# A change to a kernel

A Trainium2 kernel in raw Bass. Each change is traced through the code before it is run; then its result is given, and at the end why.

## The inputs

From the reference program:

~~~python
kernel_name = 'mk_macaron_d1_jaxref_r4_95fe4b'
~~~

The reference program's inputs, by name, type and shape:

~~~text
L0_attn_x: float32 [8, 1024, 256]
L0_attn_ln_g: float32 [256]
L0_attn_ln_b: float32 [256]
L0_attn_Wq: float32 [256, 256]
L0_attn_bq: float32 [256]
L0_attn_Wk: float32 [256, 256]
L0_attn_bk: float32 [256]
L0_attn_Wv: float32 [256, 256]
L0_attn_bv: float32 [256]
L0_attn_Wp: float32 [256, 256]
L0_attn_Wo: float32 [256, 256]
L0_attn_bo: float32 [256]
L0_attn_u_bias: float32 [16, 16]
L0_attn_v_bias: float32 [16, 16]
L0_ffn_weight: float32 [256, 256]
L0_ffn_aux_weight1: float32 [256, 256]
L0_ffn_aux_weight2: float32 [256, 256]
L0_ffn_bias: float32 [256]
~~~

## The kernel

This version passes the check below. Parts that the changes do not touch are left out, as marked.

~~~python
from contextlib import ExitStack
import concourse.bass as bass
from concourse import mybir
F32 = mybir.dt.float32
ALU = mybir.AluOpType
ACT = mybir.ActivationFunctionType
P = 128
B, S, D, H = 8, 1024, 256, 16
DH = D // H
C = D // P
EPS = 1e-5
SCALE = DH ** -0.5
STRIP = 32
GAPS = 4
HALF = S // 2
TILES = S // P
UNITS = H * B
NT = UNITS * TILES
BODY = 2 * TILES
LEAD = 8
READ_LAG = 4
RING = 8
PITCH = S + 1
QUAD = 4
VW = 32
# ... lines 26 to 31 stand in the diff
def reused(eng, sem, value):
    if not isinstance(value, int) or value > 0:
        eng.wait_ge(sem, value)
        eng.nop(nofuse=True)
def over_rounds(eng, step):
    step(0, None)
    step(1, 0)
    with eng.Fori(2, B) as b:
        step(b, b - 1)
# ... lines 41 to 46 stand in the diff
        ins = eng.bn_stats(stats[:, t, :], src[:, t, :])
    ins.then_inc(s_stats, 1)
    at_once(eng, s_stats, at + 1)
    for t in range(GROUP):
        ins = eng.bn_aggr(moments[:, t, :], stats[:, t, :])
    ins.then_inc(s_moments, 1)
    eng.wait_ge(s_moments, at + 1)
    if twice:
        ins = eng.tensor_scalar(variance, moments[:, :, 1], 1.0 + EPS, EPS * EPS, ALU.mult, ALU.add)
    else:
        ins = eng.tensor_scalar(variance, moments[:, :, 1], EPS, None, ALU.add)
    ins.then_inc(s_variance, 1)
    eng.wait_ge(s_scale, at + 1)
    for t in range(GROUP):
        ins = eng.tensor_scalar(out[:, t, :], src[:, t, :], moments[:, t, 0:1], scale[:, t:t + 1],
                                ALU.subtract, ALU.mult)
    ins.then_inc(s_out, 1)
def inverse_root(pool, keep, variance, scale, sems, at):
    pool.wait_ge(sems[2], at + 1)
    pool.tensor_tensor(scale, variance, keep["minus_half"][:, :], ALU.pow).then_inc(sems[3], 1)
def turn_rows(eng, bank0, src, ident):
    for c in range(C):
        for t in range(GROUP):
            ins = eng.transpose(bank0[:, c, t * P:(t + 1) * P], src(t, c), ident[:, :])
    return ins
def rows_times(eng, banks, xT, w):
    for t in range(GROUP):
        for c in range(C):
            ins = eng.matmul(banks[:, t // 2, (t % 2) * D:(t % 2 + 1) * D],
                             xT[:, c, t * P:(t + 1) * P], w[:, c, :], start=(c == 0), stop=(c == C - 1))
    return ins
def setup_phase(nc, keep, a):
    with ExitStack() as ctx:
        def sb(name, shape, dt=F32):
            return ctx.enter_context(nc.sbuf_tensor("su_" + name, shape, dt))
        def sem(name):
            return ctx.enter_context(nc.semaphore("su_" + name))
        w_ffn, aux1, aux2, w_pos = (sb(n, [P, C, D]) for n in ("w_ffn", "aux1", "aux2", "w_pos"))
        pe_T = sb("pe_T", [P, C, S])
        turned = sb("turned", [P, 2, C, D])
        aux12 = sb("aux12", [P, C, D])
        ln_b_rep = sb("ln_b_rep", [P, C, P])
        cols = sb("cols", [P, 6, C])
        bv_row = sb("bv_row", [P, D])
        bq_k = sb("bq_k", [P, 2, C])
        pos = sb("pos", [P, C, S])
        zeros = sb("zeros", [P, 2 * TILES])
        ps = ctx.enter_context(nc.psum_tensor("su_ps", [P, 8, 512], F32))
        loaded, pe_step, act_step, dve_step, stored = (
            sem(n) for n in ("loaded", "pe_step", "act_step", "dve_step", "stored"))
# ... lines 97 to 117 left out
        def _(sp):
            with nc.allow_non_contiguous_dma(reason="vectors of 256 by feature, and the zero column"):
                for dst, src in loads:
                    sp.dma_start(dst, src).then_inc(loaded, 16)
# ... lines 122 to 130 left out
        def _(pe):
# ... lines 132 to 138 left out
            for c in range(C):
                for n in range(2):
                    for k in range(C):
                        ins = pe.matmul(ps[:, 4 + 2 * c + n, :], w_pos[:, k, c * P:(c + 1) * P],
                                        pe_T[:, k, n * 512:(n + 1) * 512], start=(k == 0), stop=(k == C - 1))
            ins.then_inc(pe_step, 1)
            pe.wait_ge(act_step, 1)
            for r in range(C):
                for k in range(C):
                    ins = pe.matmul(ps[:, 0, r * D:(r + 1) * D], turned[:, 1, k, r * P:(r + 1) * P],
                                    aux2[:, k, :], start=(k == 0), stop=(k == C - 1))
            ins.then_inc(pe_step, 1)
            pe.wait_ge(dve_step, 2)
            for k in range(C):
                pe.matmul(ps[:, 1, 0:D], ln_b_rep[:, k, :], keep["wv"][:, k, :], start=(k == 0), stop=(k == C - 1))
            for i, w in enumerate(("wq", "wk")):
                for c in range(C):
                    for k in range(C):
                        ins = pe.matmul(ps[:, 2, 2 * i + c:2 * i + c + 1], keep[w][:, k, c * P:(c + 1) * P],
                                        cols[:, LN_B, k:k + 1], start=(k == 0), stop=(k == C - 1))
            ins.then_inc(pe_step, 1)
            pe.wait_ge(act_step, 2)
            for r in range(C):
                for k in range(C):
                    ins = pe.matmul(ps[:, 3, r * D:(r + 1) * D], turned[:, 0, k, r * P:(r + 1) * P],
                                    aux12[:, k, :], start=(k == 0), stop=(k == C - 1))
            ins.then_inc(pe_step, 1)
        @block.scalar
        def _(act):
            act.wait_ge(pe_step, 1)
            act.activation(turned[:, :, :, :].rearrange("p k c n -> p (k c) n"), ps[:, 0:4, 0:D], ACT.Copy)\
                .then_inc(act_step, 1)
            act.wait_ge(pe_step, 3)
            act.activation(aux12[:, :, :].rearrange("p c n -> p (c n)"), ps[:, 0, :], ACT.Copy).then_inc(act_step, 1)
            act.wait_ge(pe_step, 5)
            act.activation(keep["w3"][:, :, :].rearrange("p c n -> p (c n)"), ps[:, 3, :], ACT.Copy)\
                .then_inc(act_step, 1)
        @block.vector
        def _(dve):
            dve.memset(keep["minus_half"][:, :], -0.5)
            dve.memset(zeros[:, :], 0.0).then_inc(dve_step, 1)
            dve.wait_ge(loaded, 16 * n_loads)
            for c in range(C):
                ins = dve.tensor_copy(ln_b_rep[:, c, :], cols[:, LN_B, c:c + 1].to_broadcast([P, P]))
            ins.then_inc(dve_step, 1)
            dve.wait_ge(pe_step, 4)
            dve.tensor_tensor(keep["bv"][:, :], ps[:, 1, 0:D], bv_row[:, :], ALU.add)
            dve.tensor_tensor(bq_k[:, :, :].rearrange("p i c -> p (i c)"), ps[:, 2, 0:4],
                              cols[:, BQ:BK + 1, :].rearrange("p i c -> p (i c)"), ALU.add).then_inc(dve_step, 1)
            dve.wait_ge(dve_step, 3)
            dve.tensor_tensor(keep["b_qk"][:, 0, :], bq_k[:, 0, :], cols[:, U, :], ALU.add)
            dve.tensor_tensor(keep["b_qk"][:, 1, :], bq_k[:, 0, :], cols[:, V, :], ALU.add)
            dve.tensor_copy(keep["b_qk"][:, 2, :], bq_k[:, 1, :]).then_inc(dve_step, 1)
            for w in ("wq", "wk", "wv"):
                for c in range(C):
                    ins = dve.tensor_scalar(keep[w][:, c, :], keep[w][:, c, :], cols[:, LN_G, c:c + 1], None, ALU.mult)
            ins.then_inc(dve_step, 1)
            dve.wait_ge(pe_step, 2)
            dve.tensor_copy(pos[:, :, :].rearrange("p c m -> p (c m)"),
# ... lines 198 to 375 stand in the diff
            return ctx.enter_context(nc.sbuf_tensor("at_" + name, shape, dt))
        def psum(name, shape):
            return ctx.enter_context(nc.psum_tensor("at_" + name, shape, F32))
        def sem(name):
            return ctx.enter_context(nc.semaphore("at_" + name))
        def sems(name, n):
            return [sem(f"{name}{k}") for k in range(n)]
        pos_out = sb("pos_out", [P, RING, S])
        pos_in = sb("pos_in", [P, RING, S])
        neg_max = sb("neg_max", [P, RING])
        prob = [sb(f"prob{k}", [P, TILES, QUAD * P]) for k in range(2)]
        left = [sb(f"left{k}", [P, S]) for k in range(2)]
        right = [sb(f"right{k}", [P, HALF]) for k in range(2)]
        v_in = [sb(f"v_in{k}", [P, P]) for k in range(2)]
        v_aug = [sb(f"v_aug{k}", [P, TILES, VW]) for k in range(2)]
        head_T = sb("head_T", [P, QUAD * P])
        inverse = sb("inverse", [P, QUAD])
        head = [sb(f"head{k}", [P, TILES * DH]) for k in range(2)]
        ps_pos, ps_con, ps_turn = (psum(n, [P, 2, 512]) for n in ("ps_pos", "ps_con", "ps_turn"))
        ps_pv, ps_head = psum("ps_pv", [P, 512]), psum("ps_head", [P, QUAD, P])
        written, read = sems("written", RING), sems("read", RING)
        qv_in, qk_in, vals_in, head_out = (sems(n, 2) for n in ("qv_in", "qk_in", "vals_in", "head_out"))
        (pos_mm, pos_copied, con_mm, scored, shifted, turned, exped, pv_mm, pv_copied, head_mm, inverted,
         normed, v_ready, cleared, blanked) = (
            sem(n) for n in ("pos_mm", "pos_copied", "con_mm", "scored", "shifted", "turned", "exped",
                             "pv_mm", "pv_copied", "head_mm", "inverted", "normed", "v_ready", "cleared", "blanked"))
        class Tile:
            def __init__(self, r, t):
                self.r, self.t = r, t
                self.unit_in_body, self.i = t // TILES, t % TILES
                self.slot, self.side = t % RING, self.unit_in_body % 2
            def count(self, each=1, add=0):
                return self.r * (BODY * each) + (self.t * each + add)
            def rounds(self, n, add=0):
                return self.r * (16 * BODY // n) + 16 * (self.t // n + add)
            def units(self, each=1, add=0):
                return self.r * (2 * each) + (self.unit_in_body * each + add)
            def quads(self, add=0):
                return self.r * (BODY // QUAD) + (self.t // QUAD + add)
            def real(self):
                return not isinstance(self.r, int) or 0 <= self.r * BODY + self.t < NT
            def past(self, n):
                return not isinstance(self.r, int) or self.r * BODY + self.t - n >= 0
            def head_batch(self):
                r = self.r + self.unit_in_body // 2
                return r // (B // 2), (r % (B // 2)) * 2 + self.side
        def rounds(eng, step):
            last = NT // BODY - 1
            for t in range(BODY):
                step(0, t)
            with eng.Fori(1, last) as r:
                for t in range(BODY):
                    step(r, t)
# ... lines 429 to 433 left out
        def _(sp):
# ... lines 435 to 437 left out
            def load_qv(u):
                if u.past(BODY):
                    at_once(sp, pos_mm, u.units(TILES, -TILES))
                h, _ = u.head_batch()
# ... lines 442 to 446 left out
            def load_qk(u):
# ... lines 448 to 455 left out
                sp.dma_start(v_in[u.side][:, :], a["values"][h * B + b, :, :]).then_inc(vals_in[u.side], 16)
            def write(w):
                at_once(sp, pos_copied, w.count(1, 1))
                dst = score_dram[w.side, w.i * P * PITCH:(w.i + 1) * P * PITCH]
                sp.dma_start(dst.rearrange("(g u c) -> u g c", g=GAPS, c=PITCH)[:, :, 1:], pos_out[:, w.slot, :])\
                    .then_inc(written[w.slot], 16)
            def read_back(t):
# ... lines 463 to 468 left out
                src = score_dram[t.side, (t.i * P + 1) * S:(t.i * P + 1 + P) * S]
# ... lines 470 to 476 left out
            def step(r, t):
                w = Tile(r, t + LEAD)
                if w.real():
                    if w.i == 0 and Tile(r, t + LEAD + TILES).real():
                        load_qv(Tile(r, t + LEAD + TILES))
                    write(w)
                back = Tile(r, t + LEAD - READ_LAG)
                if back.real():
                    read_back(back)
                if t % TILES == 1 and Tile(r, t - 1 + TILES).real():
                    load_qk(Tile(r, t - 1 + TILES))
                done = Tile(r, t - TILES)
                if t % TILES == 5 and done.real():
                    store_head(done)
# ... lines 491 to 499 left out
            for k in range(2):
                sp.wait_ge(head_out[k], 16 * UNITS // 2)
        @block.tensor
        def _(pe):
            def strips(t, first, banks, signal):
                for n in range(2):
                    rows = slice(first + STRIP * n, first + STRIP * (n + 1))
# ... lines 507 to 549 left out
            def step(r, t):
                if Tile(r, t).real():
                    content_room(Tile(r, t))
                if Tile(r, t + LEAD).real():
                    positional_room(Tile(r, t + LEAD))
                if Tile(r, t).real():
                    strips(Tile(r, t), 0, ps_con, con_mm)
                if Tile(r, t + LEAD).real():
                    strips(Tile(r, t + LEAD), 2 * STRIP, ps_pos, pos_mm)
                if t % QUAD == 1 and Tile(r, t - 5).real():
                    times_values(Tile(r, t - 5), 0)
                if t % QUAD == 2 and Tile(r, t - 6).real():
                    times_values(Tile(r, t - 6), 1)
                if t % QUAD == 0 and Tile(r, t - 8).real():
                    fold(Tile(r, t - 8))
                if Tile(r, t - 1).real():
                    turn(Tile(r, t - 1))
# ... lines 567 to 572 left out
        def _(act):
# ... lines 574 to 588 left out
            def step(r, t):
                if Tile(r, t + LEAD).real():
                    copy_positional(Tile(r, t + LEAD))
                if Tile(r, t - 1).real():
                    exponentials(Tile(r, t - 1))
# ... lines 594 to 597 left out
        def _(dve):
# ... lines 599 to 612 left out
            def normalise(t):
# ... lines 614 to 616 left out
                dve.reciprocal(inverse[:, :], ps_head[:, :, DH]).then_inc(inverted, 1)
# ... lines 618 to 621 left out
                dve.tensor_tensor(head[t.side][:, :].rearrange("p (t d) -> p t d", d=DH)[:, QUAD * q:QUAD * (q + 1), :],
                                  ps_head[:, :, 0:DH], inverse[:, :].unsqueeze(2).to_broadcast([P, QUAD, DH]),
                                  ALU.mult).then_inc(normed, 1)
            def step(r, t):
                if Tile(r, t).real():
                    total(Tile(r, t))
                if t % QUAD == 3 and Tile(r, t - 7).real():
                    copy_products(Tile(r, t - 7))
                if t % QUAD == 0 and Tile(r, t - 8).real():
                    normalise(Tile(r, t - 8))
            rounds(dve, step)
        @block.gpsimd
        def _(pool):
            def less_maximum(t):
                at_once(pool, scored, t.count(1, 1))
                pool.tensor_scalar(pos_in[:, t.slot, :], pos_in[:, t.slot, :], -1.0, neg_max[:, t.slot:t.slot + 1],
                                   ALU.mult, ALU.add).then_inc(shifted, 1)
            def copy_values(t):
                pool.wait_ge(vals_in[t.side], t.r * 16 + 16 * (t.unit_in_body // 2 + 1))
                if t.past(BODY):
                    pool.wait_ge(pv_mm, t.units(2, -2))
                pool.nop(nofuse=True)
                pool.tensor_copy(v_aug[t.side][:, :, 0:DH], v_in[t.side][:, :].rearrange("p (j d) -> p j d", d=DH))\
                    .then_inc(v_ready, 1)
            def step(r, t):
                if Tile(r, t).real():
                    less_maximum(Tile(r, t))
                    if t % TILES == 0:
                        copy_values(Tile(r, t))
# ... lines 651 to 659 left out
def closing_phase(nc, keep, a):
    with ExitStack() as ctx:
        def pair(name, shape, dt=F32):
            return [ctx.enter_context(nc.sbuf_tensor(f"cl_{name}{k}", shape, dt)) for k in range(2)]
        def sem(name):
            return ctx.enter_context(nc.semaphore("cl_" + name))
        heads = pair("heads", [P, H, GROUP * DH])
        x1_bo, x2, z, act_in, out, by_row = (
            pair(n, [P, GROUP, D]) for n in ("x1_bo", "x2", "z", "act_in", "out", "by_row"))
        head_T, zT = pair("head_T", [P, C, ROWS]), pair("zT", [P, C, ROWS])
        stats, moments = pair("stats", [P, GROUP, 6]), pair("moments", [P, GROUP, 2])
        scale, variance = pair("scale", [P, GROUP]), pair("variance", [P, GROUP])
        ps = [ctx.enter_context(nc.psum_tensor(f"cl_ps{k}", [P, 4, 512], F32)) for k in range(2)]
        heads_in, x1_in, out_done = ([sem(f"{n}{k}") for k in range(2)] for n in ("heads_in", "x1_in", "out_done"))
        ln = [sem("ln_" + n) for n in ("stats", "moments", "variance", "scale", "out")]
        regrouped, turned1, headT, proj, x2_ready, turned2, zT_ready, ffn, biased, tanhed, out_ready = (
            sem(n) for n in ("regrouped", "turned1", "headT", "proj", "x2_ready", "turned2", "zT_ready", "ffn", "biased",
                             "tanhed", "out_ready"))
        x1_rows = a["x1"].rearrange("(g t p) d -> p g t d", p=P, t=GROUP)
# ... lines 679 to 682 left out
        def _(sp):
# ... lines 684 to 686 left out
            def load_x1(b, k):
                sp.dma_start(x1_bo[k][:, :, :], x1_rows[:, b * 2 + k, :, :]).then_inc(x1_in[k], 16)
            def step(b, c):
                if b is not None:
                    for k in range(2):
                        if c is not None:
                            sp.wait_ge(regrouped, b * 2 + (k - 1))
                        load_heads(b, k)
                    for k in range(2):
                        if c is not None:
                            sp.wait_ge(x2_ready, b * 2 + (k - 1))
                        load_x1(b, k)
                if c is not None:
                    for k in range(2):
                        sp.wait_ge(out_ready, c * 2 + (k + 1))
                        sp.dma_start(out_rows[:, c * 2 + k, :, :], out[k][:, :, :]).then_inc(out_done[k], 16)
            over_rounds(sp, step)
            for k in range(2):
                sp.wait_ge(out_done[k], 16 * B)
        @block.tensor
        def _(pe):
            def step(b, c):
                if c is not None:
                    for k in range(2):
                        pe.wait_ge(ln[4], c * 2 + (k + 1))
                        turn_rows(pe, ps[k], lambda t, f: z[k][:, t, f * P:(f + 1) * P], keep["ident"])\
                            .then_inc(turned2, 1)
                    for k in range(2):
                        pe.wait_ge(zT_ready, c * 2 + (k + 1))
                        rows_times(pe, ps[k][:, 2:4, :], zT[k], keep["w3"]).then_inc(ffn, 1)
                if b is not None:
                    for k in range(2):
                        pe.wait_ge(regrouped, b * 2 + (k + 1))
                        turn_rows(pe, ps[k], lambda t, f: by_row[k][:, t, f * P:(f + 1) * P], keep["ident"])\
                            .then_inc(turned1, 1)
                    for k in range(2):
                        pe.wait_ge(headT, b * 2 + (k + 1))
                        if c is not None:
                            pe.wait_ge(biased, c * 2 + (k + 1))
                        rows_times(pe, ps[k][:, 2:4, :], head_T[k], keep["wo"]).then_inc(proj, 1)
            over_rounds(pe, step)
        @block.scalar
        def _(act):
            def step(b, c):
                if c is not None:
                    for k in range(2):
                        act.wait_ge(turned2, c * 2 + (k + 1))
                        act.activation(zT[k][:, :, :], ps[k][:, 0:2, :], ACT.Copy).then_inc(zT_ready, 1)
                if b is not None:
                    for k in range(2):
                        act.wait_ge(heads_in[k], b * 16 + 16)
                        reused(act, turned1, b * 2)
                        act.activation(by_row[k][:, :, :].rearrange("p t (h d) -> p t h d", d=DH),
                                       heads[k][:, :, :].rearrange("p h (t d) -> p t h d", d=DH), ACT.Copy)\
                            .then_inc(regrouped, 1)
                    for k in range(2):
                        act.wait_ge(turned1, b * 2 + (k + 1))
                        act.activation(head_T[k][:, :, :], ps[k][:, 0:2, :], ACT.Copy).then_inc(headT, 1)
                if c is not None:
                    for k in range(2):
                        act.wait_ge(biased, c * 2 + (k + 1))
                        act.activation(act_in[k][:, :, :], act_in[k][:, :, :], ACT.Tanh).then_inc(tanhed, 1)
            over_rounds(act, step)
        @block.vector
        def _(dve):
            def step(b, c):
                if c is not None:
                    for k in range(2):
                        dve.wait_ge(ffn, c * 2 + (k + 1))
                        dve.tensor_tensor(act_in[k][:, :, :],
                                          ps[k][:, 2:4, :].rearrange("p a (t d) -> p (a t) d", d=D),
                                          broadcast_groups(keep["b_ffn"][:, :]), ALU.add).then_inc(biased, 1)
                    for k in range(2):
                        dve.wait_ge(tanhed, c * 2 + (k + 1))
# ... lines 761 to 765 left out
                if b is not None:
                    for k in range(2):
# ... lines 768 to 771 left out
                        dve.tensor_tensor(x2[k][:, :, :], ps[k][:, 2:4, :].rearrange("p a (t d) -> p (a t) d", d=D),
                                          x1_bo[k][:, :, :], ALU.add).then_inc(x2_ready, 1)
# ... lines 774 to 778 left out
        def _(pool):
            def step(b, c):
                if b is not None:
                    for k in range(2):
                        inverse_root(pool, keep, variance[k][:, :], scale[k][:, :], ln, b * 2 + k)
            over_rounds(pool, step)
def macaron_layer(nc, a):
    def scratch(name, shape, dt=F32):
# ... lines 787 to 793 left out
    with ExitStack() as ctx:
        def sb(name, shape, dt=F32):
            return ctx.enter_context(nc.sbuf_tensor("keep_" + name, shape, dt))
        keep = {n: sb(n, [P, C, D]) for n in ("wq", "wk", "wv", "wo", "w3")}
        keep |= {n: sb(n, [P, D]) for n in ("b_ffn", "bo", "bv")}
        keep["b_qk"] = sb("b_qk", [P, 3, C])
        keep["minus_half"] = sb("minus_half", [P, GROUP])
        keep["ident"] = sb("ident", [P, P])
# ... lines 802 to 833 left out
~~~

## The check

Each version is built for the chip and then run in the instruction-level simulator with its race detector on. The run must end, and the outputs must be finite and agree with the reference within bounds. A version can fail by a data race, a semaphore race, a deadlock, NaN or inf, wrong values, a read of memory that it has not written, or a refusal by the build. The simulator fills memory that was never written with NaN and refuses most reads of bytes that still belong to an earlier tile. The race detector takes semaphore waits and drains, with what follows from them, as order. Queue order serves between TensorE's matmuls and transposes, except in the row-tile case below; on another engine it does not order a compute instruction's write after an earlier compute instruction's read, whatever the distance. It also counts as data races, when nothing orders them, two engines on one PSUM bank and 32-partition quadrant, reads included; two matmuls from different row tiles of one tiling mode into one bank and quadrant; and two Pool instructions in which different Q7 cores both read or both write the same 16 partitions, the cores being counted from each operand's start partition. A wait on an engine's compute instruction covers its earlier compute instructions. Most reads of SBUF or PSUM bytes last written under another tensor's name are refused, padding included.

## Change 1, to the kernel above

~~~diff
--- before.py
+++ after.py
@@ -26,6 +26,7 @@
 GROUP = 4
 ROWS = GROUP * P
 GROUPS = B * S // ROWS
+X_RING = 5
 def at_once(eng, sem, value):
     eng.wait_ge(sem, value)
     eng.nop(nofuse=True)
@@ -41,6 +42,19 @@
     step(None, B - 1)
 def broadcast_groups(row, n=GROUP):
     return row.unsqueeze(1).to_broadcast([P, n, D])
+def row_stats(eng, src, stats):
+    for t in range(GROUP):
+        ins = eng.bn_stats(stats[:, t, :], src[:, t, :])
+    return ins
+def row_moments(eng, stats, moments):
+    for t in range(GROUP):
+        ins = eng.bn_aggr(moments[:, t, :], stats[:, t, :])
+    return ins
+def normal_rows(eng, src, moments, scale, out):
+    for t in range(GROUP):
+        ins = eng.tensor_scalar(out[:, t, :], src[:, t, :], moments[:, t, 0:1], scale[:, t:t + 1],
+                                ALU.subtract, ALU.mult)
+    return ins
 def layer_norm(eng, src, stats, moments, variance, scale, sems, at, out, twice):
     s_stats, s_moments, s_variance, s_scale, s_out = sems
     for t in range(GROUP):
@@ -198,178 +212,226 @@
                             ps[:, 4:8, :].rearrange("p b m -> p (b m)")).then_inc(dve_step, 1)
 def dense_phase(nc, keep, a):
     with ExitStack() as ctx:
-        def pair(name, shape, dt=F32):
-            return [ctx.enter_context(nc.sbuf_tensor(f"de_{name}{k}", shape, dt)) for k in range(2)]
+        def ring(n, name, shape, dt=F32):
+            return [ctx.enter_context(nc.sbuf_tensor(f"de_{name}{k}", shape, dt)) for k in range(n)]
         def sem(name):
             return ctx.enter_context(nc.semaphore("de_" + name))
-        x, x1, x1_bo, z1, z2, act_in = (
-            pair(n, [P, GROUP, D]) for n in ("x", "x1", "x1_bo", "z1", "z2", "act_in"))
-        z1T, z2T = pair("z1T", [P, C, ROWS]), pair("z2T", [P, C, ROWS])
+        def sems(n, name):
+            return [sem(f"{name}{k}") for k in range(n)]
+        x = ring(X_RING, "x", [P, GROUP, D])
+        x1, x1_bo, z1, z2, act_in = (ring(2, n, [P, GROUP, D]) for n in ("x1", "x1_bo", "z1", "z2", "act_in"))
+        z1T, z2T = ring(2, "z1T", [P, C, ROWS]), ring(2, "z2T", [P, C, ROWS])
         (stats1, moments1, variance1, scale1), (stats2, moments2, variance2, scale2) = (
-            (pair(f"stats{n}_", [P, GROUP, 6]), pair(f"moments{n}_", [P, GROUP, 2]),
-             pair(f"variance{n}_", [P, GROUP]), pair(f"scale{n}_", [P, GROUP])) for n in (1, 2))
-        qk = pair("qk", [P, 3, C, ROWS])
-        values = ctx.enter_context(nc.sbuf_tensor("de_values", [P, UNITS * P], F32))
-        ps = [ctx.enter_context(nc.psum_tensor(f"de_ps{k}", [P, 4, 512], F32)) for k in range(2)]
-        x_in = [sem(f"x_in{k}") for k in range(2)]
-        x1_out = [sem(f"x1_out{k}") for k in range(2)]
-        qk_out = [sem(f"qk_out{k}") for k in range(2)]
-        ln1 = [sem("ln1_" + n) for n in ("stats", "moments", "variance", "scale", "out")]
-        ln2 = [sem("ln2_" + n) for n in ("stats", "moments", "variance", "scale", "out")]
+            (ring(2, f"stats{n}_", [P, GROUP, 6]), ring(2, f"moments{n}_", [P, GROUP, 2]),
+             ring(2, f"variance{n}_", [P, GROUP]), ring(2, f"scale{n}_", [P, GROUP])) for n in (1, 2))
+        qk = ring(2, "qk", [P, 3, C, ROWS])
+        values = ring(2, "values", [P, H * P])
+        ps_a, ps_b = (ctx.enter_context(nc.psum_tensor(f"de_ps_{n}", [P, 2, 512], F32)) for n in ("a", "b"))
+        ps_qk = ctx.enter_context(nc.psum_tensor("de_ps_qk", [P, 4, 512], F32))
+        x_in, x1_out, qk_out, v_out = sems(X_RING, "x_in"), sems(2, "x1_out"), sems(2, "qk_out"), sems(2, "v_out")
+        stats1_ready, moments1_ready, variance1_ready, scale1_ready, z1_ready = (
+            sem(n + "1_ready") for n in ("stats", "moments", "variance", "scale", "z"))
+        stats2_ready, moments2_ready, variance2_ready, scale2_ready, z2_ready = (
+            sem(n + "2_ready") for n in ("stats", "moments", "variance", "scale", "z"))
         (turned1, zT1, ffn, biased, tanhed, x1_ready, x1_bo_ready, turned2, zT2, qk_mm, q_copied, k_copied,
-         v_mm, v_copied, v_out) = (
+         v_mm, v_copied) = (
             sem(n) for n in ("turned1", "zT1", "ffn", "biased", "tanhed", "x1_ready", "x1_bo_ready", "turned2",
-                             "zT2", "qk_mm", "q_copied", "k_copied", "v_mm", "v_copied", "v_out"))
+                             "zT2", "qk_mm", "q_copied", "k_copied", "v_mm", "v_copied"))
         rows = a["L0_attn_x"].rearrange("b (g t p) d -> p (b g) t d", p=P, t=GROUP)
         x1_rows = a["x1"].rearrange("(g t p) d -> p g t d", p=P, t=GROUP)
-        half = S // ROWS
+        value_rows = a["values"].rearrange("(h b) p n -> b p h n", b=B)
         block = ctx.enter_context(nc.Block())
+        def real(g):
+            return 0 <= g < GROUPS
+        steps = range(-4, GROUPS + 1)
         @block.sync
         def _(sp):
-            def load(b, k):
-                sp.dma_start(x[k][:, :, :], rows[:, b * half + k, :, :]).then_inc(x_in[k], 16)
-            def step(b, c):
-                if b is not None:
-                    for k in range(2):
-                        if not isinstance(b, int) or b > 0:
-                            sp.wait_ge(x1_ready, b * 2 + (k - 1))
-                        load(b, k)
-                    for k in range(2):
-                        sp.wait_ge(x1_bo_ready, b * 2 + (k + 1))
-                        sp.dma_start(x1_rows[:, b * 2 + k, :, :], x1_bo[k][:, :, :]).then_inc(x1_out[k], 16)
-                if c is not None:
-                    for k in range(2):
-                        for o, copied in enumerate((q_copied, q_copied, k_copied)):
-                            sp.wait_ge(copied, c * 2 + (k + 1))
-                            dst = a["qk_rows"][o, c, :, k * ROWS:(k + 1) * ROWS]
-                            sp.dma_start(dst.rearrange("(c p) s -> p c s", p=P), qk[k][:, o, :, :])\
-                                .then_inc(qk_out[k], 16)
-            over_rounds(sp, step)
-            sp.wait_ge(v_copied, GROUPS)
-            sp.dma_start(a["values"].rearrange("u p n -> p u n"),
-                         values[:, :].rearrange("p (u n) -> p u n", n=P)).then_inc(v_out, 16)
+            def load(g):
+                sp.dma_start(x[g % X_RING][:, :, :], rows[:, g, :, :]).then_inc(x_in[g % X_RING], 16)
+            for g in range(X_RING):
+                load(g)
+            for g in steps:
+                if real(g - 1) and g % 2 == 0:
+                    b = (g - 1) // 2
+                    sp.wait_ge(v_copied, g)
+                    sp.dma_start(value_rows[b], values[b % 2][:, :].rearrange("p (h n) -> p h n", n=P))\
+                        .then_inc(v_out[b % 2], 16)
+                if real(g - 1):
+                    b, k = (g - 1) // 2, (g - 1) % 2
+                    for o, copied in ((2, k_copied), (0, q_copied), (1, q_copied)):
+                        sp.wait_ge(copied, g)
+                        dst = a["qk_rows"][o, b, :, k * ROWS:(k + 1) * ROWS]
+                        sp.dma_start(dst.rearrange("(c p) s -> p c s", p=P), qk[k][:, o, :, :])\
+                            .then_inc(qk_out[k], 16)
+                if real(g + 2):
+                    sp.wait_ge(x1_bo_ready, g + 3)
+                    sp.dma_start(x1_rows[:, g + 2, :, :], x1_bo[g % 2][:, :, :]).then_inc(x1_out[g % 2], 16)
+                    if real(g + 2 + X_RING):
+                        sp.wait_ge(x1_ready, g + 3)
+                        load(g + 2 + X_RING)
             for k in range(2):
-                sp.wait_ge(x1_out[k], 16 * B)
-                sp.wait_ge(qk_out[k], 16 * 3 * B)
-            sp.wait_ge(v_out, 16)
+                sp.wait_ge(x1_out[k], 16 * GROUPS // 2)
+                sp.wait_ge(qk_out[k], 16 * 3 * GROUPS // 2)
+                sp.wait_ge(v_out[k], 16 * B // 2)
         @block.tensor
         def _(pe):
-            def step(b, c):
-                if c is not None:
-                    for k in range(2):
-                        pe.wait_ge(ln2[4], c * 2 + (k + 1))
-                        reused(pe, v_copied, c * 2)
-                        turn_rows(pe, ps[k], lambda t, f: z2[k][:, t, f * P:(f + 1) * P], keep["ident"])\
-                            .then_inc(turned2, 1)
-                if b is not None:
-                    for k in range(2):
-                        pe.wait_ge(ln1[4], b * 2 + (k + 1))
-                        if c is not None:
-                            reused(pe, k_copied, c * 2)
-                        turn_rows(pe, ps[k][:, 2:4, :], lambda t, f: z1[k][:, t, f * P:(f + 1) * P], keep["ident"])\
-                            .then_inc(turned1, 1)
-                    for k in range(2):
-                        pe.wait_ge(zT1, b * 2 + (k + 1))
-                        rows_times(pe, ps[k][:, 2:4, :], z1T[k], keep["w3"]).then_inc(ffn, 1)
-                if c is not None:
-                    for k in range(2):
-                        pe.wait_ge(zT2, c * 2 + (k + 1))
-                        if b is not None:
-                            pe.wait_ge(biased, b * 2 + (k + 1))
-                        for i, w in enumerate(("wq", "wk")):
-                            for f in range(C):
-                                for kk in range(C):
-                                    ins = pe.matmul(ps[k][:, 2 * i + f, :], keep[w][:, kk, f * P:(f + 1) * P],
-                                                    z2T[k][:, kk, :], start=(kk == 0), stop=(kk == C - 1))
-                        ins.then_inc(qk_mm, 1)
-                    for k in range(2):
-                        pe.wait_ge(q_copied, c * 2 + (k + 1))
-                        rows_times(pe, ps[k][:, 0:2, :], z2T[k], keep["wv"]).then_inc(v_mm, 1)
-            over_rounds(pe, step)
+            for g in steps:
+                if real(g + 3):
+                    pe.wait_ge(z1_ready, g + 4)
+                    if real(g - 2):
+                        pe.wait_ge(v_copied, g - 1)
+                    turn_rows(pe, ps_a, lambda t, f: z1[(g + 3) % 2][:, t, f * P:(f + 1) * P], keep["ident"])\
+                        .then_inc(turned1, 1)
+                if real(g + 2):
+                    pe.wait_ge(zT1, g + 3)
+                    if real(g):
+                        pe.wait_ge(zT2, g + 1)
+                    elif real(g + 1):
+                        pe.wait_ge(biased, g + 2)
+                    rows_times(pe, ps_b, z1T[g % 2], keep["w3"]).then_inc(ffn, 1)
+                if real(g - 1):
+                    if real(g + 3):
+                        pe.wait_ge(zT1, g + 4)
+                    elif real(g - 2):
+                        pe.wait_ge(v_copied, g - 1)
+                    rows_times(pe, ps_a, z2T[(g - 1) % 2], keep["wv"]).then_inc(v_mm, 1)
+                if real(g + 1):
+                    pe.wait_ge(z2_ready, g + 2)
+                    if real(g + 2):
+                        pe.wait_ge(biased, g + 3)
+                    else:
+                        pe.wait_ge(zT2, g + 1)
+                    turn_rows(pe, ps_b, lambda t, f: z2[(g + 1) % 2][:, t, f * P:(f + 1) * P], keep["ident"])\
+                        .then_inc(turned2, 1)
+                if real(g):
+                    pe.wait_ge(zT2, g + 1)
+                    if real(g - 1):
+                        pe.wait_ge(q_copied, g)
+                        pe.wait_ge(k_copied, g)
+                    for i, w in enumerate(("wq", "wk")):
+                        for f in range(C):
+                            for kk in range(C):
+                                ins = pe.matmul(ps_qk[:, 2 * i + f, :], keep[w][:, kk, f * P:(f + 1) * P],
+                                                z2T[g % 2][:, kk, :], start=(kk == 0), stop=(kk == C - 1))
+                    ins.then_inc(qk_mm, 1)
         @block.scalar
         def _(act):
-            def step(b, c):
-                if c is not None:
-                    for k in range(2):
-                        act.wait_ge(turned2, c * 2 + (k + 1))
-                        reused(act, v_mm, c * 2)
-                        act.activation(z2T[k][:, :, :], ps[k][:, 0:2, :], ACT.Copy).then_inc(zT2, 1)
-                if b is not None:
-                    for k in range(2):
-                        act.wait_ge(turned1, b * 2 + (k + 1))
-                        reused(act, ffn, b * 2)
-                        act.activation(z1T[k][:, :, :], ps[k][:, 2:4, :], ACT.Copy).then_inc(zT1, 1)
-                    for k in range(2):
-                        act.wait_ge(biased, b * 2 + (k + 1))
-                        act.activation(act_in[k][:, :, :], act_in[k][:, :, :], ACT.Tanh).then_inc(tanhed, 1)
-                if c is not None:
-                    for k in range(2):
-                        act.wait_ge(qk_mm, c * 2 + (k + 1))
-                        reused(act, qk_out[k], c * 16 * 3)
-                        for o in range(2):
-                            for f in range(C):
-                                ins = act.activation(
-                                    qk[k][:, o, f, :].rearrange("p (t u g) -> p t g u", u=P // GAPS, g=GAPS),
-                                    ps[k][:, f, :].rearrange("p (t g u) -> p t g u", u=P // GAPS, g=GAPS),
-                                    ACT.Identity, bias=keep["b_qk"][:, o, f:f + 1])
-                        ins.then_inc(q_copied, 1)
-            over_rounds(act, step)
+            for g in steps:
+                if real(g + 3):
+                    act.wait_ge(turned1, g + 4)
+                    if real(g + 1):
+                        act.wait_ge(ffn, g + 2)
+                    act.activation(z1T[(g + 3) % 2][:, :, :], ps_a[:, :, :], ACT.Copy).then_inc(zT1, 1)
+                if real(g - 1):
+                    k = (g - 1) % 2
+                    act.wait_ge(qk_mm, g)
+                    if g > 2:
+                        act.wait_ge(qk_out[k], 16 * 3 * ((g - 1) // 2))
+                    for o in range(2):
+                        for f in range(C):
+                            ins = act.activation(
+                                qk[k][:, o, f, :].rearrange("p (t u g) -> p t g u", u=P // GAPS, g=GAPS),
+                                ps_qk[:, f, :].rearrange("p (t g u) -> p t g u", u=P // GAPS, g=GAPS),
+                                ACT.Identity, bias=keep["b_qk"][:, o, f:f + 1])
+                    ins.then_inc(q_copied, 1)
+                if real(g + 2):
+                    act.wait_ge(biased, g + 3)
+                    act.activation(act_in[g % 2][:, :, :], act_in[g % 2][:, :, :], ACT.Tanh).then_inc(tanhed, 1)
+                if real(g + 1):
+                    act.wait_ge(turned2, g + 2)
+                    if real(g - 1):
+                        act.wait_ge(v_mm, g)
+                    act.activation(z2T[(g + 1) % 2][:, :, :], ps_b[:, :, :], ACT.Copy).then_inc(zT2, 1)
         @block.vector
         def _(dve):
-            def step(b, c):
-                if b is not None:
-                    for k in range(2):
-                        dve.wait_ge(x_in[k], b * 16 + 16)
-                        reused(dve, turned1, b * 2)
-                        layer_norm(dve, x[k], stats1[k], moments1[k], variance1[k][:, :], scale1[k][:, :], ln1,
-                                   b * 2 + k, z1[k], False)
-                    for k in range(2):
-                        dve.wait_ge(ffn, b * 2 + (k + 1))
-                        dve.tensor_tensor(act_in[k][:, :, :],
-                                          ps[k][:, 2:4, :].rearrange("p a (t d) -> p (a t) d", d=D),
-                                          broadcast_groups(keep["b_ffn"][:, :]), ALU.add).then_inc(biased, 1)
-                    for k in range(2):
-                        g = b * 2 + k
-                        dve.wait_ge(tanhed, g + 1)
-                        reused(dve, x1_bo_ready, b * 2)
-                        dve.scalar_tensor_tensor(x1[k][:, :, :].rearrange("p t d -> p (t d)"),
-                                                 act_in[k][:, :, :].rearrange("p t d -> p (t d)"), 0.5,
-                                                 x[k][:, :, :].rearrange("p t d -> p (t d)"), ALU.mult, ALU.add)\
-                            .then_inc(x1_ready, 1)
-                        dve.wait_ge(x1_ready, g + 1)
-                        reused(dve, turned2, b * 2)
-                        layer_norm(dve, x1[k], stats2[k], moments2[k], variance2[k][:, :], scale2[k][:, :], ln2, g,
-                                   z2[k], True)
-                if c is not None:
-                    for k in range(2):
-                        dve.wait_ge(qk_mm, c * 2 + (k + 1))
-                        reused(dve, qk_out[k], c * 16 * 3)
-                        for f in range(C):
-                            ins = dve.tensor_scalar(qk[k][:, 2, f, :], ps[k][:, 2 + f, :], keep["b_qk"][:, 2, f:f + 1],
-                                                    None, ALU.add)
-                        ins.then_inc(k_copied, 1)
-                    for k in range(2):
-                        dve.wait_ge(v_mm, c * 2 + (k + 1))
-                        dst = values[:, :].rearrange("p (h bt d) -> p bt h d", h=H, d=DH)
-                        dve.tensor_tensor(dst[:, bass.ds(c * TILES + k * GROUP, GROUP), :, :],
-                                          ps[k][:, 0:2, :].rearrange("p a (t h d) -> p (a t) h d", h=H, d=DH),
-                                          broadcast_groups(keep["bv"][:, :]).rearrange("p t (h d) -> p t h d", d=DH),
-                                          ALU.add).then_inc(v_copied, 1)
-            over_rounds(dve, step)
+            def copy_keys(g):
+                k = g % 2
+                dve.wait_ge(qk_mm, g + 1)
+                if g > 1:
+                    dve.wait_ge(qk_out[k], 16 * 3 * (g // 2))
+                for f in range(C):
+                    ins = dve.tensor_scalar(qk[k][:, 2, f, :], ps_qk[:, 2 + f, :], keep["b_qk"][:, 2, f:f + 1], None,
+                                            ALU.add)
+                ins.then_inc(k_copied, 1)
+            def statistics1(g):
+                dve.wait_ge(x_in[g % X_RING], 16 * (g // X_RING + 1))
+                row_stats(dve, x[g % X_RING], stats1[g % 2]).then_inc(stats1_ready, 1)
+                at_once(dve, stats1_ready, g + 1)
+                row_moments(dve, stats1[g % 2], moments1[g % 2]).then_inc(moments1_ready, 1)
+                dve.wait_ge(moments1_ready, g + 1)
+                dve.tensor_scalar(variance1[g % 2][:, :], moments1[g % 2][:, :, 1], EPS, None, ALU.add)\
+                    .then_inc(variance1_ready, 1)
+            def normalise1(g):
+                dve.wait_ge(scale1_ready, g + 1)
+                if real(g - 2):
+                    dve.wait_ge(turned1, g - 1)
+                normal_rows(dve, x[g % X_RING], moments1[g % 2], scale1[g % 2], z1[g % 2]).then_inc(z1_ready, 1)
+            def add_bias(g):
+                dve.wait_ge(ffn, g + 1)
+                dve.tensor_tensor(act_in[g % 2][:, :, :], ps_b[:, :, :].rearrange("p a (t d) -> p (a t) d", d=D),
+                                  broadcast_groups(keep["b_ffn"][:, :]), ALU.add).then_inc(biased, 1)
+            def residual(g):
+                dve.wait_ge(tanhed, g + 1)
+                dve.scalar_tensor_tensor(x1[g % 2][:, :, :].rearrange("p t d -> p (t d)"),
+                                         act_in[g % 2][:, :, :].rearrange("p t d -> p (t d)"), 0.5,
+                                         x[g % X_RING][:, :, :].rearrange("p t d -> p (t d)"), ALU.mult, ALU.add)\
+                    .then_inc(x1_ready, 1)
+            def copy_values(g):
+                b, k = g // 2, g % 2
+                dve.wait_ge(v_mm, g + 1)
+                if b > 1:
+                    dve.wait_ge(v_out[b % 2], 16 * (b // 2))
+                dst = values[b % 2][:, :].rearrange("p (h t d) -> p t h d", h=H, d=DH)
+                dve.tensor_tensor(dst[:, k * GROUP:(k + 1) * GROUP, :, :],
+                                  ps_a[:, :, :].rearrange("p a (t h d) -> p (a t) h d", h=H, d=DH),
+                                  broadcast_groups(keep["bv"][:, :]).rearrange("p t (h d) -> p t h d", d=DH),
+                                  ALU.add).then_inc(v_copied, 1)
+            def statistics2(g):
+                dve.wait_ge(x1_ready, g + 1)
+                row_stats(dve, x1[g % 2], stats2[g % 2]).then_inc(stats2_ready, 1)
+                at_once(dve, stats2_ready, g + 1)
+                row_moments(dve, stats2[g % 2], moments2[g % 2]).then_inc(moments2_ready, 1)
+                dve.wait_ge(moments2_ready, g + 1)
+                dve.tensor_scalar(variance2[g % 2][:, :], moments2[g % 2][:, :, 1], 1.0 + EPS, EPS * EPS, ALU.mult,
+                                  ALU.add).then_inc(variance2_ready, 1)
+            def add_bo(g):
+                if g > 1:
+                    dve.wait_ge(x1_out[g % 2], 16 * (g // 2))
+                dve.tensor_tensor(x1_bo[g % 2][:, :, :], x1[g % 2][:, :, :], broadcast_groups(keep["bo"][:, :]),
+                                  ALU.add).then_inc(x1_bo_ready, 1)
+            def normalise2(g):
+                dve.wait_ge(scale2_ready, g + 1)
+                if real(g - 2):
+                    dve.wait_ge(turned2, g - 1)
+                normal_rows(dve, x1[g % 2], moments2[g % 2], scale2[g % 2], z2[g % 2]).then_inc(z2_ready, 1)
+            for g in steps:
+                if real(g - 1):
+                    copy_keys(g - 1)
+                if real(g + 4):
+                    statistics1(g + 4)
+                if real(g + 2):
+                    add_bias(g + 2)
+                if real(g + 4):
+                    normalise1(g + 4)
+                if real(g + 2):
+                    residual(g + 2)
+                if real(g - 1):
+                    copy_values(g - 1)
+                if real(g + 2):
+                    statistics2(g + 2)
+                    add_bo(g + 2)
+                    normalise2(g + 2)
         @block.gpsimd
         def _(pool):
-            def step(b, c):
-                if b is not None:
-                    for k in range(2):
-                        inverse_root(pool, keep, variance1[k][:, :], scale1[k][:, :], ln1, b * 2 + k)
-                    for k in range(2):
-                        inverse_root(pool, keep, variance2[k][:, :], scale2[k][:, :], ln2, b * 2 + k)
-                    for k in range(2):
-                        pool.wait_ge(x1_ready, b * 2 + (k + 1))
-                        reused(pool, x1_out[k], b * 16)
-                        pool.tensor_tensor(x1_bo[k][:, :, :], x1[k][:, :, :], broadcast_groups(keep["bo"][:, :]),
-                                           ALU.add).then_inc(x1_bo_ready, 1)
-            over_rounds(pool, step)
+            for g in steps:
+                if real(g + 4):
+                    pool.wait_ge(variance1_ready, g + 5)
+                    pool.tensor_tensor(scale1[g % 2][:, :], variance1[g % 2][:, :], keep["minus_half"][:, :], ALU.pow)\
+                        .then_inc(scale1_ready, 1)
+                if real(g + 2):
+                    pool.wait_ge(variance2_ready, g + 3)
+                    pool.tensor_tensor(scale2[g % 2][:, :], variance2[g % 2][:, :], keep["minus_half"][:, :], ALU.pow)\
+                        .then_inc(scale2_ready, 1)
 def attention_phase(nc, keep, a):
     with ExitStack() as ctx:
         def sb(name, shape, dt=F32):
~~~

### Trace

Step 1. Hunks in order.
- `X_RING = 5` is a new ring length for `x`.
- `row_stats`, `row_moments` and `normal_rows` split the body of `layer_norm`.
- `dense_phase` allocations: `x` has 5 slots, the other tiles 2, and `values` becomes two [P, 2048] buffers. `ps_a` and `ps_b` take 2 banks each and `ps_qk` takes 4.
- Semaphores: `x_in` is x5, `x1_out`, `qk_out` and `v_out` are x2, and the rest are single counters.
- The sync, tensor, scalar, vector and gpsimd streams are rewritten over `steps = range(-4, 17)` with GROUPS = 8*1024/512 = 16. Pool's `x1_bo` add moves to DVE.

Step 2. Space and shapes. In SBUF, `x` is 5*4096 = 20480 bytes, ten group tiles are 40960, four transposed tiles 16384, `qk` 24576 and `values` 16384. That is about 116 KiB plus small tiles, and the old `values` alone held 64 KiB. PSUM uses 2+2+4 = 8 banks, exactly all. The values layout was `(h bt d)` with bt = b*8+t. Now `values[b % 2]` is `(h t d)`, and the DRAM side is `(h b) p n -> b p h n`, so unit h*8+b receives n = t*16+d as before. Nothing is illegal: Pool touches only SBUF, and the DVE ops take at most one PSUM tensor.

Step 3. `x` and its loads. Groups 0..4 load first. `load(g + 2 + X_RING)` waits `x1_ready >= g+3`, so at g=-2 group 5 reuses slot 0 after `residual(0)`, the last reader. `statistics1(5)` waits `x_in[0] >= 32`, and only two loads can have counted there. The ring holds.

Step 4. `ps_qk`. At PE step g, `pe.wait_ge(q_copied, g)` and `pe.wait_ge(k_copied, g)` cover group g-1. ACT reads banks 0,1 of it and DVE reads banks 2,3, so the readers never share a bank. The `qk` slots wait for `qk_out[k] >= 48*(j//2)`, with j the group. For j=2 that is 48, the three DMAs of group 0. The K DMA of group 2 cannot start before `copy_keys(2)` has seen 48, so no later increment can fill the count.

Step 5. `ps_b`. Step -2 writes ffn(0). At step -1, ffn(1) takes the `elif real(g + 1)` branch and waits `biased >= 1`, then turn2(0) waits `biased >= 2`. At step 0, ffn(2) waits `zT2 >= 1`. At the end, step 14, turn2(15) waits `zT2 >= 15`, so group 14 has been copied out. These banks are guarded on every trip.

Step 6. `ps_a`, middle and last trips. At step 5, turn1(8) waits `v_copied >= 4`, meaning V(3), the last use, has been read. V(4) then waits `zT1 >= 9`, meaning ACT has read turn1(8). At step 13 no turn remains, and V(12) waits `v_copied >= 12`. At step 12, turn1(15) was followed by V(11) behind `zT1 >= 16`. All of these are ordered.

Step 7. `ps_a`, first trips. The question is what stands between ACT's read of one transpose and the next transpose while no V product exists. The lines are `pe.wait_ge(z1_ready, g + 4)`, then `if real(g - 2): pe.wait_ge(v_copied, g - 1)`, then `turn_rows(pe, ps_a, ...)`.
- Step -3: PE waits `z1_ready >= 1` and writes turn1(0) into both banks, giving `turned1` = 1. `real(-1)` is false for the ffn, so nothing else follows.
- ACT step -3: waits `turned1 >= 1` and reads `ps_a[:, :, :]` into `z1T[0]`, giving `zT1` = 1.
- Step -2: PE waits `z1_ready >= 2`, and `real(-4)` is false. It writes turn1(1) into the same two banks. `pe.wait_ge(zT1, 1)` comes only afterwards, before ffn(0).

Step 8. A hidden chain could still order them, so `z1_ready` = 2 is followed backwards. DVE step -3 runs `statistics1(1)` and `normalise1(1)`. The waits are `x_in[1] >= 16`, `stats1_ready >= 2`, `moments1_ready >= 2` and `scale1_ready >= 2`. The `turned1` wait is skipped because `real(-1)` is false. `scale1_ready` comes from Pool behind `variance1_ready >= 2`, again DVE. `add_bias(-1)` does not exist. No ACT increment lies on this chain, so ACT's read of `ps_a` for group 0 and PE's write for group 1 are unordered. They touch the same bytes, and the same banks and quadrants. The Trainium skill's PSUM page says two engines there need a semaphore guard by bank and quadrant, as the hardware does not arbitrate.

Step 9. The same gap at the next trips.
- Step -1, turn1(2): needs `zT1 >= 2`. PE has seen only `zT1 >= 1`. `z1_ready >= 3` adds `turned1 >= 1` and `ffn >= 1`, which do not imply ACT's second copy.
- Step 0, turn1(3): `real(-2)` is false, and PE has seen `zT1 >= 2` where 3 is needed.
- Step 1, turn1(4): `real(-1)` is false, and the latest direct wait was `zT1 >= 3`.
From step 2 on, V(0) at step 1 has waited `zT1 >= 5`, and the gap closes. The fault lies in the prologue, starting with the first pair.

Step 10. Remaining places. `z1T` reuse waits `ffn >= g+2`. `z2T` reuse waits `v_mm >= g`, which also covers qk(g-1), issued earlier on PE. `z1` waits `turned1 >= g-1` and `z2` waits `turned2 >= g-1`. `moments1[g % 2]` is rewritten only after the `stats1_ready` wait, which covers the older `normal_rows`. Pool's `scale1` write waits `variance1_ready`, which DVE issues after that same read. `x1` is rewritten after a later `stats2_ready` wait, and `x1_bo` waits `x1_out`. `values[b % 2]` waits `v_out >= 16*(b//2)`, and b=2 needs 16.

Step 11. Deadlock. In a middle step, ffn(g+2) needs `zT2` from ACT step g-1, which needs `turned2` and `v_mm` from PE step g-1. `copy_values(g-1)` needs V(g-1), which needs `zT1 >= g+4` from a transpose earlier in that same PE step. SP waits for `v_copied >= g`, which DVE makes before `add_bo(g+2)`, while that needs only an `x1_out` from SP step g-2. No cycle appears.

Step 12. Weighing. The values would probably survive, since a whole DVE layer norm lies between two early transposes while ACT's copy is short. A detector that takes waits and drains, with what follows from them, as order does not credit that distance. The forecast is a data race on `ps_a`: the PE transpose of group 1 against the ACT copy of group 0. It is present on every schedule and ahead of anything else found.

Verdict before the run: it fails with a data race (chance of passing: 4 in 100).

### Result

The version failed with a data race.

~~~text
PsumBankConflict: PSUM bank conflict (core 0): PE WRITE(de_ps_a) and the earlier Activation READ(de_ps_a) both use PSUM bank 0, partitions 0-31, and nothing orders them: the earlier instruction is Activation instruction #4 and engine PE is only synchronized with Activation instructions through #3.
Prior Instruction I-1139 : ACT Activation wait:S[de_turned1]>=1 out=[dt.float32@de_z1T0_set:[[1024, 128], [1, 1024]]] in=[dt.float32@de_ps_a_set:[[1024, 128], [1, 1024]], 0, 1, 0] func=ActivationFunctionType.Copy  update:S[de_zT1]++1
Current Instruction I-354 :  PE Matmult wait:S[de_z1_ready]>=2 out=[dt.float32@de_ps_a_set:[[1024, 128], [1, 128]]] in=[dt.float32@keep_ident_set:[[128, 128], [1, 128]], dt.float32@de_z11_set:[[1024, 128], [1, 128]]] start_tensor_calc=True stop_tensor_calc=True is_transpose=True tile_size=(128, 128) tile_position=(0, 0) 
~~~

## Trying a fix

Steps 7 to 9 found this fault: `z1_ready` >= 2 admits turn1(1) to `de_ps_a` while Activation #4, the group 0 copy that raises `zT1`, is unordered. Groups 1 to 4 each need the preceding `zT1` count before `turn_rows`; the existing `v_copied` wait serves from group 5 onward.

~~~diff
--- before.py
+++ after.py
@@ -281,4 +281,6 @@
                     if real(g - 2):
                         pe.wait_ge(v_copied, g - 1)
+                    elif real(g + 2):
+                        pe.wait_ge(zT1, g + 3)
                     turn_rows(pe, ps_a, lambda t, f: z1[(g + 3) % 2][:, t, f * P:(f + 1) * P], keep["ident"])\
                         .then_inc(turned1, 1)
~~~

The new branch runs at steps -2 to 1 and waits for `zT1` counts 1 to 4, each from the ACT copy of the group just transposed. That copy needs `turned1` and at most `ffn >= g + 1`, both from earlier PE steps, so the wait closes no cycle. No space or count changes. The `ps_b`, `ps_qk` and DMA counts were recounted without another gap; the remaining risk is a fault in the lines left out. Chance of passing: 90 in 100.

The patched version passed the check.

The pass bears out `zT1` as the missing order, and no second fault showed in the simulator. The message names only the first pair, group 1 against group 0; that groups 2 to 4 need it too rests on the counts of step 9; the patched version was not run on a chip. The patch cures the fault and adds only the order that the shared banks need. It gives up the unordered overlap of PE's early transposes with ACT's copies of the groups before them. No other printed place shows the slip.

## Why change 1 failed

The rule that decides the case is the check's: two engines on one PSUM bank and quadrant need an order, reads included, and the order must come from semaphore waits or drains.

The earlier passing kernel gave each `k` its own `ps[k][:, 2:4, :]`. `pe.wait_ge(zT1, b * 2 + (k + 1))` stood before those banks were written again.

The chip has the same hazard: the Trainium skill's PSUM page says that a colliding read mostly returns wrong data. Whether the two accesses would overlap in time was not run.

The trace in hindsight. The forecast was right. Step 7 decided it by running the prologue trips, and step 8 by following `z1_ready` back through DVE and Pool. Both hold. Step 9 holds too: turn1(2), turn1(3) and turn1(4) need `zT1` 2, 3 and 4, while PE's latest direct waits gave 1, 2 and 3. The `tanhed` waits behind DVE add nothing newer. The pass of the patched version also agrees with steps 3 to 6, 10 and 11 on `ps_b`, `ps_qk`, the `x` ring and the deadlock question. None of the deciding steps rested on left-out lines.

To carry over. When a software pipeline shares one PSUM buffer between two products and the guard is the later product's counter, run the prologue trips in which that product does not yet exist. Check that the first product's own reader is ordered before each rewrite, by a direct wait or by a chain of waits.
